# A change to a kernel

A Trainium2 kernel in raw Bass. Each change is traced through the code before it is run; then its result is given, and at the end why.

## The inputs

From the reference program:

~~~python
kernel_name = 'mk_lm_tower_d2_tok_ids2048_r4_48239a'
~~~

The reference program's inputs, by name, type and shape:

~~~text
x: int32 [8, 256]
L0_tok_Wq: float32 [4, 512, 128]
L0_tok_Wk: float32 [4, 512, 128]
L0_attn_Wr: float32 [2048, 512]
L0_attn_Wk: float32 [2048, 512]
L0_attn_Wv: float32 [2048, 512]
L0_attn_Wo: float32 [512, 2048]
L0_attn_time_decay: float32 [16, 128]
L0_attn_time_first: float32 [16, 128]
L0_attn_time_mix_k: float32 [1, 1, 512]
L0_attn_time_mix_v: float32 [1, 1, 512]
L0_attn_time_mix_r: float32 [1, 1, 512]
L0_ffn_w1: float32 [2048, 512]
L0_ffn_b1: float32 [2048]
L0_ffn_w2: float32 [512, 2048]
L0_ffn_b2: float32 [512]
L1_attn_Wq: float32 [512, 2048]
L1_attn_Wk: float32 [512, 2048]
L1_attn_Wv: float32 [512, 2048]
L1_attn_Wo: float32 [2048, 512]
L1_ffn_lut: float32 [16]
L1_ffn_gate_idx: int32 [1376, 512]
L1_ffn_up_idx: int32 [1376, 512]
L1_ffn_down_idx: int32 [512, 1376]
~~~

## The kernel

This version passes the check below. Parts that the changes do not touch are left out, as marked.

~~~python
from contextlib import ExitStack
import concourse.bass as bass
from concourse import mybir
ALU = mybir.AluOpType
ACT = mybir.ActivationFunctionType
AX = mybir.AxisListType
F32 = mybir.dt.float32
F16 = mybir.dt.float16
BF16 = mybir.dt.bfloat16
I32 = mybir.dt.int32
I16 = mybir.dt.int16
P = 128
B, S, D = 8, 256, 512
KT = D // P
NTOK = B * S
NT = NTOK // P
CH = 512
NC = NTOK // CH
TPC = CH // P
LAYERS = 4
# ... lines 21 to 23 left out
PW = 2048
EPS = 1e-5
SCALE = float(P) ** -0.5
RG = 2
# ... lines 28 to 45 left out
C_MR, C_MK, C_MV, C_DECAY, C_FIRST, C_B1, C_LUT = 0, 4, 8, 12, 28, 44, 60
N_PAR = 76
K_ID, K_MASK, K_IOTA, K_ROW, K_PET, K_PE = 0, 128, 256, 260, 772, 1796
N_CONST = K_PE + 2 * D
PASSES = ((0, 0), (0, 1), (1, 0))
def build(nc, a):
    with ExitStack() as ctx:
        def sb(name, shape, dt):
            return ctx.enter_context(nc.sbuf_tensor(name, shape, dt))
        def sem(name):
            return ctx.enter_context(nc.semaphore(name))
        h = sb("h", [P, NT, D], F32)
        planes = sb("planes", [P, 6, KT * NTOK], F16)
        wa = sb("wa", [P, 16384], F16)
        stg = sb("stg", [P, 2, PW], F32)
        ident = sb("ident", [P, P], F32)
        identb = sb("identb", [P, P], BF16)
        maskb = sb("maskb", [P, P], BF16)
        par = sb("par", [P, N_PAR], F32)
        mixc = sb("mixc", [P, 12], F32)
# ... lines 66 to 68 left out
        lutx = sb("lutx", [P, 8], I32)
        stat = sb("stat", [P, TPC, 6], F32)
        mv = sb("mv", [P, NT, 2], F32)
        rstd = sb("rstd", [P, NT], F32)
        half = sb("half", [P, TPC], F32)
        wsum = sb("wsum", [P, 8], F32)
        wsc = sb("wsc", [P, 8], F32)
# ... lines 76 to 79 left out
        ps = ctx.enter_context(nc.psum_tensor("ps", [P, 8, 512], F32))
        dec_dram = a["glu_dec"]
        def w32(at, n):
            return work[:, at:at + n]
        def w16(at, n):
            return work[:, at:at + n // 2].bitcast(F16)
# ... lines 86 to 106 stand in the diff
        to_ps, to_hi, to_free = sem("to_ps"), sem("to_hi"), sem("to_free")
        tow_done = sem("tow_done")
        ln_stat, ln_rstd, ln_x_ready, ln_T, ln_hi, ln_done = (sem(x) for x in ("ln_stat", "ln_rstd", "ln_x_ready", "ln_T", "ln_hi", "ln_done"))
        mix_tmp, mix_y, mix_hi, mix_lo = sem("mix_tmp"), sem("mix_y"), sem("mix_hi"), sem("mix_lo")
        r_ps, k2_ps, v_ps = sem("r_ps"), sem("k2_ps"), sem("v_ps")
        r_sb, k_sb, kv_sb, scan_done, s_sb, o32_sb, o_hi, o_lo = (sem(x) for x in ("r_sb", "k_sb", "kv_sb", "scan_done", "s_sb", "o32_sb", "o_hi", "o_lo"))
        wo_ps, wo_acc = sem("wo_ps"), sem("wo_acc")
        idx_in, dec_out = sem("idx_in"), sem("dec_out")
        par_cur = sem("par_cur")
        h_ps, g32, g_hi, g_lo = sem("h_ps"), sem("g32"), sem("g_hi"), sem("g_lo")
        mv_ps, mv_hi, mv_lo, mo_ps, mo_hi, mo_lo, mw_ps, mw_acc = (sem(x) for x in ("mv_ps", "mv_hi", "mv_lo", "mo_ps", "mo_hi", "mo_lo", "mw_ps", "mw_acc"))
        ga_ps, up_ps, silu_sb, prod_sb, gl_hi, gl_lo = (sem(x) for x in ("ga_ps", "up_ps", "silu_sb", "prod_sb", "gl_hi", "gl_lo"))
        out_sem = sem("out_sem")
        tick = sem("tick")
        te, ve, se, ge = nc.tensor, nc.vector, nc.scalar, nc.gpsimd
        def wait_apart(eng, which, value):
            eng.wait_ge(which, value)
            eng.sem_inc(tick, 1)
# ... lines 125 to 131 left out
        def halves(slot, piece, n=PW):
            at = piece * 2 * PW
            return [slot[:, at:at + n], slot[:, at + PW:at + PW + n]]
        def pe_project(u, bank, done, w, x):
            for kt in range(KT):
                for n, (i, j) in enumerate(PASSES):
                    mm = te.matmul(ps[:, bank, :], w(i, kt), x(j, kt), start=(kt == 0 and n == 0),
                                   stop=(kt == KT - 1 and n == 2))
            mm.then_inc(done, 1)
        def pe_scores(pe, u):
            pe.wait_ge(q_split, u + 1)
            pe.wait_ge(k_split, u + 1)
            for b in range(2):
# ... lines 145 to 152 left out
                mm = te.matmul(second[:, P:S], identb[:, :], maskb[:, :], start=False, stop=True)
            mm.then_inc(scored, 1)
        def pe_transpose_probs(pe, u):
            pe.wait_ge(probs, u + 1)
            for b in range(2):
                for i in range(3):
                    at = b * 384 + i * P
                    mm = te.transpose(ps[:, 4 + b, i * P:i * P + P], prob[:, at:at + P], ident[:, :])
            mm.then_inc(pT_ps, 1)
        def act_q(act, u):
            act.wait_ge(q_ps, u + 1)
            se.activation(qs[0], ps[:, 0, :], ACT.Copy, scale=SCALE).then_inc(q_hi, 1)
        def act_k(act, u):
            act.wait_ge(k_ps, u + 1)
            se.activation(ks[0], ps[:, 1, :], ACT.Copy).then_inc(k_hi, 1)
        def dve_q(dve, u):
            dve.wait_ge(q_hi, u + 1)
            ve.scalar_tensor_tensor(qs[1], ps[:, 0, :], SCALE, qs[0], ALU.mult, ALU.subtract).then_inc(q_split, 1)
        def dve_k(dve, u):
            dve.wait_ge(k_hi, u + 1)
            ve.tensor_tensor(ks[1], ps[:, 1, :], ks[0], ALU.subtract).then_inc(k_split, 1)
        def dve_max(dve, u):
            dve.wait_ge(scored, u + 1)
            ve.tensor_reduce(nmax[:, 0:2], ps[:, 2, 0:S].rearrange("p (b k) -> p b k", b=2), AX.X, ALU.max, negate=True)
            ve.tensor_reduce(nmax[:, 2:4], ps[:, 3, :].rearrange("p (b k) -> p b k", b=2), AX.X, ALU.max, negate=True).then_inc(row_max, 1)
        def act_exp(act, u):
            act.wait_ge(row_max, u + 1)
            for b in range(2):
                se.activation(prob[:, b * 384:b * 384 + P], ps[:, 2, b * P:b * P + P], ACT.Exp,
                              bias=nmax[:, b:b + 1], accum_out=rsum[:, b:b + 1])
                last = se.activation(prob[:, b * 384 + P:b * 384 + 384], ps[:, 3, b * S:b * S + S], ACT.Exp,
                                     bias=nmax[:, 2 + b:3 + b], accum_out=rsum[:, 2 + b:3 + b])
            last.then_inc(exps, 1)
        def dve_norm(dve, u):
# ... lines 187 to 189 left out
            for b in range(2):
                x = prob[:, b * 384:b * 384 + P]
                ve.tensor_scalar(x, x, rinv[:, b:b + 1], None, ALU.mult)
                x = prob[:, b * 384 + P:b * 384 + 384]
                last = ve.tensor_scalar(x, x, rinv[:, 2 + b:3 + b], None, ALU.mult)
            last.then_inc(probs, 1)
        pT_view = ps[:, 4:6, 0:384]
        def act_pT(act, u):
            act.wait_ge(pT_ps, u + 1)
            se.activation(pT[0].rearrange("p (b k) -> p b k", b=2), pT_view, ACT.Copy).then_inc(pT_hi, 1)
        def dve_pT(dve, u):
            dve.wait_ge(pT_hi, u + 1)
# ... lines 202 to 207 stand in the diff
                if isinstance(l, int):
                    return wa[:, at + l * 1024:at + l * 1024 + P]
                return wa[:, bass.ds(l * 1024 + at, P)]
            pe_project(u, bank, done, w, lambda j, kt: tokT[j][:, kt, c * CH:c * CH + CH])
# ... lines 212 to 217 stand in the diff
                pe.wait_ge(to_free, (96 + 4 * c + n + 1) if last_layer else u * 8 + n + 1)
                if kind == "T":
# ... lines 220 to 229 stand in the diff
                    k0 = c * TPC + 2 * b
# ... lines 231 to 248 stand in the diff
            chain(ins)
            for j in range(TPC):
                ins = ve.bn_aggr(mv[:, c * TPC + j, :], stat[:, j, :])
            chain(ins)
            ve.tensor_scalar(rstd[:, c * TPC:c * TPC + TPC], mv[:, c * TPC:c * TPC + TPC, 1], EPS, None, ALU.add).then_inc(ln_stat, 1)
        def ln_pool_chunk(pool, f, c):
            pool.wait_ge(ln_stat, 4 * f + c + 1)
            r = rstd[:, c * TPC:c * TPC + TPC]
            ge.tensor_tensor(r, r, half[:, :], ALU.pow).then_inc(ln_rstd, 1)
        def ln_dve_x(dve, f, c, j):
            e = 16 * f + 4 * c + j
            tt = c * TPC + j
            if j == 0:
# ... lines 262 to 268 stand in the diff
            pe.wait_ge(ln_x_ready, e + 1)
# ... lines 270 to 276 stand in the diff
            tt = c * TPC + j
            act.wait_ge(ln_T, e + 1)
            src = ln_bank(e).rearrange("p (k t) -> p k t", k=KT)
            se.activation(tokT[0][:, :, tt * P:tt * P + P], src, ACT.Copy).then_inc(ln_hi, 1)
        def ln_dve_lo(dve, f, c, j):
            e = 16 * f + 4 * c + j
            tt = c * TPC + j
            dve.wait_ge(ln_hi, e + 1 - 16)
            src = ln_bank(e).rearrange("p (k t) -> p k t", k=KT)
            ve.tensor_tensor(tokT[1][:, :, tt * P:tt * P + P], src, tokT[0][:, :, tt * P:tt * P + P],
                             ALU.subtract).then_inc(ln_done, 1)
        def ln_chunk(eng, part, f, c):
            for j in range(TPC):
                part(eng, f, c, j)
        def last_pair(eng, p, pairs):
            return eng.If(p > pairs - 2)
        def first_pair(eng, p):
            return eng.If(p < 1)
        O_RW, O_FF, O_GL = 0, 4 * NC * R_GROUPS, 4 * NC * (R_GROUPS + F_GROUPS)
        def out_tile(pe, n, bank, pairs):
            pe.wait_ge(wo_acc, n + 1)
            for m, (x, y) in enumerate(pairs):
                mm = te.matmul(ps[:, bank, :], x, y, start=(m == 0), stop=(m == len(pairs) - 1))
            mm.then_inc(wo_ps, 1)
        def accumulate(dve, n, bank, tt):
            dve.wait_ge(wo_ps, n + 5)
            ve.tensor_tensor(h[:, tt, :], ps[:, bank, :], h[:, tt, :], ALU.add).then_inc(wo_acc, 1)
# ... lines 304 to 310 stand in the diff
        o_buf = w32(2052, 512)
        oT = [[[w16(2564 + ((par_ * 2 + m) * 2 + i) * 256, 512) for i in range(2)] for m in range(RG)] for par_ in range(2)]
        D0 = 2564 + 8 * 256
        dec_idx = w32(D0, DEC).bitcast(I32)
        dec_v = w32(D0 + DEC, 8 * DEC).rearrange("p (j n) -> p j n", j=8)
        dec_m = [work[:, D0 + 9 * DEC + i * DEC // 2:D0 + 9 * DEC + (i + 1) * DEC // 2].bitcast(I16) for i in range(3)]
        assert D0 + 10.5 * DEC <= WORK
        def rw_w(slot, what, i, kt, m):
            at = (what % 2) * 1024 + kt * RG * P + m * P
            return halves(slot, what // 2)[i][:, at:at + P]
        def rw_wo(slot, i, m):
            at = 1024 + m * D
            return halves(slot, 1)[i][:, at:at + D]
        WR_RW = LAYERS
# ... lines 325 to 343 left out
        def rw_pe_proj(pe, p, s):
            g, c = s // 4, s % 4
            slot = weight_slot("rwkv", g)
            if c == 0:
                pe.wait_ge(w_ready, p * 4 + WR_RW + 2 * g + 2)
            for m in range(RG):
# ... lines 350 to 354 left out
                for what, done in ((0, r_ps), (1, k2_ps), (2, v_ps)):
                    for kt in range(KT):
                        for z, (i, j) in enumerate(PASSES):
                            mm = te.matmul(ps[:, 3 * m + what, :], rw_w(slot, what, i, kt, m),
                                           mix[what][j][:, kt, c * CH:c * CH + CH], start=(kt == 0 and z == 0),
                                           stop=(kt == KT - 1 and z == 2))
                    mm.then_inc(done, 1)
# ... lines 362 to 383 left out
        def rw_dve(dve, p, s, m):
# ... lines 385 to 397 left out
            for b in range(2):
                ins = ve.tensor_tensor_scan(s_buf[:, b, 1:257], w, kv_buf[:, b, 1:257], 0.0, ALU.mult, ALU.add)
# ... lines 400 to 409 left out
        def dec_block(dve, p, i):
# ... lines 411 to 419 left out
            lut = par[:, C_LUT:C_LUT + 16].bitcast(I32)
# ... lines 421 to 434 left out
            for b, n in ((0, 4), (1, 2), (2, 1)):
                pairs = dec_v[:, 0:8:8 // (2 * n), :].rearrange("p (n two) c -> p n two c", two=2)
                mask = dec_m[b].rearrange("p (n c) -> p n c", n=1).to_broadcast([P, n, DEC])
                ins = ve.copy_predicated(pairs[:, :, 0, :], mask, pairs[:, :, 1, :])
# ... lines 439 to 452 left out
        def split(pool, k, before, dst, nth, n=PW):
# ... lines 454 to 460 left out
        def ff_pe_proj(pe, p, s):
# ... lines 462 to 465 left out
            for m in range(4):
# ... lines 467 to 469 left out
                for kt in range(KT):
                    at = kt * CH + m * P
                    for x in range(2):
                        mm = te.matmul(ps[:, m, :], slot[:, at:at + P], tokT[x][:, kt, c * CH:c * CH + CH],
# ... lines 474 to 519 left out
        MU = LAYERS * NC
        vT = [[planes[:, 4, (q * 2 + i) * 2048:(q * 2 + i) * 2048 + 2048].rearrange("p (t d) -> p t d", t=TPC) for i in range(2)] for q in range(2)]
        oH = [[[planes[:, 5, ((q * 4 + j) * 2 + i) * 512:((q * 4 + j) * 2 + i) * 512 + 512] for i in range(2)] for j in range(4)] for q in range(2)]
        VB, OB, FB = 7, 6, 7
# ... lines 524 to 532 left out
        def mo_v(pe, p, s, j):
# ... lines 534 to 540 left out
            tt = c * TPC + j
            for kt in range(KT):
                for z, (x, y) in enumerate(PASSES):
                    mm = te.matmul(ps[:, VB, :], tokT[x][:, kt, tt * P:tt * P + P], halves(slot, 2)[y][:, kt * CH:kt * CH + CH],
# ... lines 545 to 548 left out
        def mo_out(pe, p, s, tt, prev_slot):
# ... lines 550 to 553 left out
            for z, (x, y) in enumerate(pairs):
                mm = te.matmul(ps[:, FB, :], x, y, start=(z == 0), stop=(z == len(pairs) - 1))
            mm.then_inc(mw_ps, 1)
        def mo_pv(pe, p, s, j):
            u = mo_u(p, s, j)
            pe.wait_ge(pT_split, u + 1)
            for b in range(2):
# ... lines 561 to 563 left out
                for z, (x, y) in enumerate(PASSES):
                    mm = te.matmul(ps[:, OB, b * S + P:b * S + S], vT[s % 2][x][:, 2 * b + 1, j * P:j * P + P],
# ... lines 566 to 622 left out
        def mo_dve(dve, p, s, j, nround, nstep, rcond, scond):
# ... lines 624 to 639 left out
            ve.tensor_tensor(oH[s % 2][j][1], ps[:, OB, :], oH[s % 2][j][0], ALU.subtract).then_inc(mo_lo, 1)
# ... lines 641 to 647 left out
        def gl_pe_proj(pe, t):
            g, c = GL_T[t]
            slot = weight_slot("glu", g)
            if c == 0:
                pe.wait_ge(w_ready, WR_GL + 3 * g + 3)
            for m in range(G_TILES[g]):
# ... lines 654 to 656 left out
                W = G_TILES[g] * P
                for piece, done in ((0, ga_ps), (1, up_ps)):
                    bank = 2 * (n % 2) + piece
                    for kt in range(KT):
                        for z, (i, j) in enumerate(PASSES):
                            at = kt * W + m * P
                            mm = te.matmul(ps[:, bank, :], halves(slot, piece)[i][:, at:at + P],
                                           tokT[j][:, kt, c * CH:c * CH + CH], start=(kt == 0 and z == 0),
                                           stop=(kt == KT - 1 and z == 2))
                    mm.then_inc(done, 1)
# ... lines 667 to 676 left out
        def gl_act(act, t):
            g, c = GL_T[t]
            for m in range(G_TILES[g]):
# ... lines 680 to 683 left out
                se.activation(sg_buf[n % 2], ps[:, 2 * (n % 2), :], ACT.Silu).then_inc(silu_sb, 1)
# ... lines 685 to 687 left out
                se.activation(hT[t % 2][m][0], sg_buf[n % 2], ACT.Copy).then_inc(gl_hi, 1)
        def gl_dve(dve, t):
            g, c = GL_T[t]
            for m in range(G_TILES[g]):
                n = gl_base(t) + m
                dve.wait_ge(silu_sb, n + 1)
                dve.wait_ge(up_ps, n + 1)
# ... lines 695 to 705 stand in the diff
            src = ln_bank(e).rearrange("p (k t) -> p k t", k=KT)
            se.activation(xT32[:, :, b, at:at + P], src, ACT.Copy).then_inc(ln_done, 1)
        def mix_ops(c):
            return [(12 * c + 3 * kt + w, kt, w) for kt in range(KT) for w in range(3)]
        def mix_pool(pool, c):
            for e, kt, w in mix_ops(c):
                if e % 12 == 0:
                    pool.wait_ge(ln_done, 4 * c + 4)
                if e >= 2:
                    pool.wait_ge(mix_y, e - 1)
                col = (0, 4, 8)[w] + kt
                ge.tensor_scalar(mix_t[e % 2].rearrange("p (b t) -> p b t", b=2), xT32[:, kt, :, 0:256],
                                 mixc[:, col:col + 1], 0.0, ALU.mult, ALU.add).then_inc(mix_tmp, 1)
# ... lines 719 to 748 stand in the diff
            tok_out_mm(pe, u, c, isinstance(l, int) and l == LAYERS - 1)
        def tok_act(act, l, c, nxt):
            u = l * 4 + c
            last = isinstance(l, int) and l == LAYERS - 1
# ... lines 753 to 758 stand in the diff
                se.activation(tok_dst(c, n, 0), ps[:, 6 + n % 2, :], ACT.Copy).then_inc(to_hi, 1)
            if not last:
                out(0), out(1)
            if nxt is not None:
                act_exp(act, u + 1)
# ... lines 764 to 776 stand in the diff
                dve_q(dve, u + 1)
                dve_k(dve, u + 1)
# ... lines 779 to 784 stand in the diff
                    dve.wait_ge(to_ps, 96 + 4 * c + n + 1)
                    ve.tensor_copy(h[:, c * TPC + i, :], ps[:, 6 + n % 2, :]).then_inc(to_free, 1)
                else:
                    dve.wait_ge(to_hi, u * 8 + n + 1)
                    ve.tensor_tensor(tok_dst(c, n, 1), ps[:, 6 + n % 2, :], tok_dst(c, n, 0), ALU.subtract).then_inc(to_free, 1)
            n_out = 4 if last else 8
            for n in range(n_out // 2):
                out(n)
            if nxt is not None:
# ... lines 794 to 803 stand in the diff
            with eng.Fori(0, pairs) as p:
                for s in range(8):
                    if s < 7:
                        nxt(eng, p, s + 1)
                    else:
                        with eng.If(p < pairs - 1):
                            nxt(eng, p + 1, 0)
                    own(eng, p, s)
        row = setup32[:, 0:D]
        peT = setup32[:, D:D + KT * S].rearrange("p (k t) -> p k t", k=KT)
        pe_rows = setup32[:, D + KT * S:D + KT * S + 2 * D].rearrange("p (a d) -> p a d", a=2)
# ... lines 815 to 836 stand in the diff
            for i in range(2 * F_GROUPS):
                if i < 2:
                    sp.wait_ge(w_ready, LAYERS - 1 + i)
                else:
                    sp.wait_ge(abs_done, i - 1)
                sp.dma_start(stg[:, i % 2, :], a["ff_w"][i]).then_inc(stg_full[i % 2], 16)
            for i in range(4):
                if i < 2:
                    sp.wait_ge(abs_done, 2 * F_GROUPS - 1 + i)
                else:
                    sp.wait_ge(w_ready, WR_RW + i - 1)
                sp.dma_start(stg[:, i % 2, :], a["rw_w"][i]).then_inc(stg_full[i % 2], 16)
            sp.wait_ge(mix_lo, 12 * NC)
            sp.dma_start(dec_idx, a["glu_idx"][:, 0:DEC]).then_inc(idx_in, 16)
            with sp.Fori(0, RW_PAIRS) as p:
                def rw_piece(k):
                    wait_apart(sp, w_ready, p * 4 + WR_RW + 4 + k - 1)
                    with last_pair(sp, p, RW_PAIRS):
                        sp.dma_start(stg[:, k % 2, :], a["ff_w"][k]).then_inc(stg_full[k % 2], 16)
                    with sp.If(p < RW_PAIRS - 1):
                        sp.dma_start(stg[:, k % 2, :], a["rw_w"][bass.ds(at_most(p * 4 + 4 + k, 2 * R_GROUPS - 1), 1)].rearrange("a p n -> (a p) n")).then_inc(stg_full[k % 2], 16)
# ... lines 858 to 873 left out
            sp.dma_start(b2row, a["b2"]).then_inc(b2_in, 16)
            with sp.Fori(2, F_GROUPS) as q:
                for k in range(2):
                    wait_apart(sp, w_ready, q * 2 + WR_FF + k - 1)
                    sp.dma_start(stg[:, k, :], a["ff_w"][bass.ds(q * 2 + k, 1)].rearrange("a p n -> (a p) n")).then_inc(stg_full[k], 16)
            with sp.Fori(0, 2 * M_GROUPS) as q:
                for k in range(2):
                    wait_apart(sp, w_ready, q * 2 + WR_MO + k - 1)
                    sp.dma_start(stg[:, k, :], a["mo_w"][bass.ds(q * 2 + k, 1)].rearrange("a p n -> (a p) n")).then_inc(stg_full[k], 16)
            sp.wait_ge(dec_out, 16 * DEC_BLOCKS + 16)
            at = 0
            for i in range(9):
                n = (G_WIDTH if i % 3 < 2 else D_WIDTH)[i // 3]
                sp.wait_ge(w_ready, WR_GL + i - 1)
                sp.dma_start(stg[:, i % 2, 0:n], dec_dram[:, at:at + n]).then_inc(stg_full[i % 2], 16)
                at += n
            for c in range(NC):
                sp.wait_ge(wo_acc, 2 + O_GL + 4 * (2 * NC + c) + 4)
                sp.dma_start(a["out"][:, c * TPC:c * TPC + TPC, :], h[:, c * TPC:c * TPC + TPC, :]).then_inc(out_sem, 16)
# ... lines 893 to 913 stand in the diff
                ternary(pool, k, P_FF // 2 + g, k, dst, 2 * g + k)
            with pool.Fori(0, RW_PAIRS) as p:
                for s in range(8):
                    rw_pool(pool, p, s)
                    if s >= 5:
                        with last_pair(pool, p, RW_PAIRS):
                            ln_pool_chunk(pool, 1, s - 5)
                    if s in (1, 2):
                        with pool.If(p > 0):
                            pool.wait_ge(wo_ps, p * 32 + 4)
                            rw_split(1, p, s - 1)
                    if s in (5, 6):
                        with pool.If(p < RW_PAIRS - 1):
                            pool.wait_ge(wo_ps, p * 32 + 20)
                            rw_split(0, p + 1, s - 5)
# ... lines 929 to 951 left out
            gl_w(0)
            for c in range(NC):
                ln_pool_chunk(pool, 3, c)
            gl_w(1)
            pool.wait_ge(wo_ps, O_GL + 20)
# ... lines 957 to 979 stand in the diff
                    if s < 7:
                        rw_act(act, p, s + 1)
                    else:
                        with act.If(p < RW_PAIRS - 1):
                            rw_act(act, p + 1, 0)
            ln_chunk(act, ln_act, 1, 0)
            ff_act(act, 0, 0)
            ln_chunk(act, ln_act, 1, 1)
            with act.Fori(0, FF_PAIRS) as p:
                for s in range(8):
                    if s < 7:
                        ff_act(act, p, s + 1)
                        if s < 2:
                            with first_pair(act, p):
                                ln_chunk(act, ln_act, 1, s + 2)
# ... lines 995 to 1008 left out
            for t in range(len(GL_T)):
                gl_act(act, t)
                if t < NC - 1:
                    ln_chunk(act, ln_act, 3, t + 1)
        @block.vector
        def _(dve):
            k = [0]
            def chain(ins):
                k[0] += 1
                ins.then_inc(dve_chain, 1)
                dve.wait_ge(dve_chain, k[0])
            ve.memset(ones, 1.0).then_inc(to_free, 2)
            ve.memset(wsum[:, :], 0.0).then_inc(wo_ps, 4)
            ve.memset(half[:, :], -0.5).then_inc(wo_acc, 2)
            ve.memset(rsum[:, :], 0.0).then_inc(dec_out, 16)
# ... lines 1024 to 1072 stand in the diff
            dve.wait_ge(act_chain, 2)
            for m in range(RG):
                rw_dve(dve, 0, 0, m)
            with dve.Fori(0, RW_PAIRS) as p:
                for s in range(8):
                    for m in range(RG):
# ... lines 1079 to 1105 left out
            with dve.Fori(0, FF_PAIRS) as p:
                for s in range(8):
# ... lines 1108 to 1118 left out
                    if s >= 4:
                        with first_pair(dve, p):
                            dve.wait_ge(b2_in, 16)
                            dve.wait_ge(wo_acc, 2 + O_FF + 4 * (s + 1))
                            for tt in range((s - 4) * TPC, (s - 3) * TPC):
                                ins = ve.tensor_tensor(h[:, tt, :], h[:, tt, :], b2row, ALU.add)
                            ins.then_inc(b2_added, 1)
                            dve.wait_ge(b2_added, s - 3)
# ... lines 1127 to 1147 left out
            ln_chunk(dve, ln_dve_lo, 3, 0)
            dve.wait_ge(mw_acc, 8 + 64)
            ln_dve_chunk(dve, 3, 3, chain)
            ln_chunk(dve, ln_dve_x, 3, 1)
            for t in range(len(GL_T)):
                gl_dve(dve, t)
                if t < NC - 1:
                    ln_chunk(dve, ln_dve_lo, 3, t + 1)
                if t < NC - 2:
                    ln_chunk(dve, ln_dve_x, 3, t + 2)
                if t > 0:
                    for j in range(TPC):
                        accumulate(dve, O_GL + 4 * (t - 1) + j, 6 + j % 2, GL_T[t - 1][1] * TPC + j)
            for j in range(TPC):
# ... lines 1162 to 1169 stand in the diff
            tower(pe, tok_pe)
# ... lines 1171 to 1182 stand in the diff
            ff_pe_proj(pe, 0, 0)
            ln_chunk(pe, ln_pe, 1, 1)
            def ff_pe_next(pe, p, s):
                if 1 <= s < NC:
                    with first_pair(pe, p):
                        pe.wait_ge(ln_done, 16 + 4 * (s + 1))
                ff_pe_proj(pe, p, s)
                if 1 <= s < NC - 1:
                    with first_pair(pe, p):
                        ln_chunk(pe, ln_pe, 1, s + 1)
            steps8(pe, FF_PAIRS, ff_pe_out, ff_pe_next)
            ln_chunk(pe, ln_pe, 2, 0)
            pe.wait_ge(ln_done, 36)
# ... lines 1196 to 1202 left out
            pe.wait_ge(ln_done, 48)
# ... lines 1204 to 1208 left out
            pe.wait_ge(ln_done, 52)
            gl_pe_proj(pe, 0)
            ln_chunk(pe, ln_pe, 3, 1)
            for t in range(len(GL_T)):
                if t < len(GL_T) - 1:
                    if t + 1 < NC:
                        pe.wait_ge(ln_done, 48 + 4 * (t + 2))
# ... lines 1216 to 1219 left out
def kernel(**inputs):
# ... lines 1221 to 1224 left out
    W = {k: np.asarray(v) for k, v in inputs.items()}
# ... lines 1226 to 1233 left out
    tok_w = np.stack([flat(rows(W["L0_tok_Wq"][i], P), rows(W["L0_tok_Wk"][i], P)) for i in range(LAYERS)])
# ... lines 1235 to 1249 left out
    parts, at = [], 0
# ... lines 1251 to 1256 left out
    par = flat(cols(W["L0_attn_time_mix_r"]), cols(W["L0_attn_time_mix_k"]), cols(W["L0_attn_time_mix_v"]),
# ... lines 1258 to 1262 left out
    enc = np.zeros((S, D), f)
# ... lines 1264 to 1266 left out
    consts = np.concatenate([
        np.eye(P, dtype=f), np.where(i[None, :] > i[:, None], f(-1e30), f(0)),
        (i[:, None] + P * np.arange(KT)[None, :]).astype(f),
        np.broadcast_to(np.arange(D, dtype=f), (P, D)), flat(rows(enc.T, S)), flat(rows(enc, D))], axis=1)
# ... lines 1271 to 1283 left out
~~~

## The check

Each version is built for the chip and then run in the instruction-level simulator with its race detector on. The run must end, and the outputs must be finite and agree with the reference within bounds. A version can fail by a data race, a semaphore race, a deadlock, NaN or inf, wrong values, a read of memory that it has not written, or a refusal by the build. The simulator fills memory that was never written with NaN and refuses most reads of bytes that still belong to an earlier tile.

## Change 1, to the kernel above

~~~diff
--- before.py
+++ after.py
@@ -86,21 +86,23 @@
         def act_T(plane):
             return planes[:, plane, :].rearrange("p (k t) -> p k t", k=KT)
         tokT = [act_T(0), act_T(1)]
-        encR = [planes[:, 2 + i, :].rearrange("p (t d) -> p t d", t=NT) for i in range(2)]
+        def encR(half_, tt):
+            at = (tt % TPC) * NTOK + (tt // TPC) * CH
+            return planes[:, 2 + half_, at:at + D]
         setup32 = planes[:, 4:6, :].rearrange("p a b -> p (a b)").bitcast(F32)
         qs = [w16(i * 256, CH) for i in range(2)]
         ks = [w16(512 + i * 256, CH) for i in range(2)]
         prob = w32(1024, 768)
         pT = [w16(1792 + i * 384, 768) for i in range(2)]
         b2row = w32(5382, 512)
-        tok_tmp = [w32(2560 + i * 512, 512) for i in range(2)]
-        consts_in, b2_in, b2_added = sem("consts_in"), sem("b2_in"), sem("b2_added")
+        tok_tmp = [w32(2560 + i * 512, 512) for i in range(4)]
+        consts_in, rest_in, b2_in, b2_added = sem("consts_in"), sem("rest_in"), sem("b2_in"), sem("b2_added")
         stg_full = [sem(f"stg_full{i}") for i in range(2)]
         setup_done, abs_done, wsum_ps, scale_done = sem("setup_done"), sem("abs_done"), sem("wsum_ps"), sem("scale_done")
         w_ready = sem("w_ready")
         dve_chain, act_chain, pool_chain = sem("dve_chain"), sem("act_chain"), sem("pool_chain")
         dec_chain = sem("dec_chain")
-        enc32, enc_hi, enc_lo = sem("enc32"), sem("enc_hi"), sem("enc_lo")
+        enc32, enc_hi, enc_lo, enc_lo_rows = sem("enc32"), sem("enc_hi"), sem("enc_lo"), sem("enc_lo_rows")
         q_ps, k_ps, q_hi, k_hi, q_split, k_split = (sem(x) for x in ("q_ps", "k_ps", "q_hi", "k_hi", "q_split", "k_split"))
         scored, row_max, exps, inv_sum, probs = (sem(x) for x in ("scored", "row_max", "exps", "inv_sum", "probs"))
         pT_ps, pT_hi, pT_split = sem("pT_ps"), sem("pT_hi"), sem("pT_split")
@@ -202,6 +204,10 @@
             ve.tensor_tensor(pT[1].rearrange("p (b k) -> p b k", b=2), pT_view,
                              pT[0].rearrange("p (b k) -> p b k", b=2), ALU.subtract).then_inc(pT_split, 1)
         def tok_project(pe, l, u, c, q, bank, done):
+            if q == 0:
+                pe.wait_ge(enc_lo, 4 * (c + 1))
+                if c == 0:
+                    pe.wait_ge(w_ready, l + 1)
             base = 8192
             def w(i, kt):
                 at = base + i * 4096 + q * 512 + kt * P
@@ -212,6 +218,7 @@
         TOK_OUT = [("T", i) for i in range(KT)] + [("R", i) for i in (1, 0, 3, 2)]
         def tok_out_mm(pe, u, c, last_layer):
             pe.wait_ge(pT_split, u + 1)
+            pe.wait_ge(enc_lo_rows, 4 * (c + 1))
             outs = TOK_OUT[4:] if last_layer else TOK_OUT
             for n, (kind, i) in enumerate(outs):
                 bank = 6 + n % 2
@@ -220,10 +227,10 @@
                     for b in range(2):
                         k0 = c * TPC + 2 * b
                         for m, (x, y) in enumerate(PASSES):
-                            te.matmul(ps[:, bank, b * S:b * S + S], encR[x][:, k0, i * P:i * P + P],
+                            te.matmul(ps[:, bank, b * S:b * S + S], encR(x, k0)[:, i * P:i * P + P],
                                       pT[y][:, b * 384:b * 384 + S], start=(m == 0), stop=False)
                         for m, (x, y) in enumerate(PASSES):
-                            mm = te.matmul(ps[:, bank, b * S + P:b * S + S], encR[x][:, k0 + 1, i * P:i * P + P],
+                            mm = te.matmul(ps[:, bank, b * S + P:b * S + S], encR(x, k0 + 1)[:, i * P:i * P + P],
                                            pT[y][:, b * 384 + S:b * 384 + 384], start=False, stop=(m == 2))
                 else:
                     b, late = i // 2, i % 2
@@ -231,18 +238,21 @@
                     terms = [(k0, P if late else 0)] + ([(k0 + 1, S)] if late else [])
                     for z, (kk, at) in enumerate(terms):
                         for m, (x, y) in enumerate(PASSES):
-                            mm = te.matmul(ps[:, bank, :], pT[y][:, b * 384 + at:b * 384 + at + P], encR[x][:, kk, :],
+                            mm = te.matmul(ps[:, bank, :], pT[y][:, b * 384 + at:b * 384 + at + P], encR(x, kk),
                                            start=(z == 0 and m == 0), stop=(z == len(terms) - 1 and m == 2))
                 mm.then_inc(to_ps, 1)
         def tok_dst(c, n, half_):
             kind, i = TOK_OUT[n]
             if kind == "T":
                 return tokT[half_][:, i, c * CH:c * CH + CH]
-            return encR[half_][:, c * TPC + i, :]
+            return encR(half_, c * TPC + i)
         def ln_x(e):
-            return w32((1536 if e < 16 else 5382) + e % 4 * 512, 512)
+            if e < 16:
+                x = planes[:, 4 + e % 4 // 2, :].bitcast(F32).rearrange("p (k t) -> p k t", k=KT)
+                return x[:, 2 * (e % 2):2 * (e % 2) + 2, (NTOK - CH) // 2:NTOK // 2]
+            return w32(5382 + e % 4 * 512, 512).rearrange("p (k t) -> p k t", k=2)
         def ln_bank(e):
-            return ps[:, 4 + e % 2, :]
+            return ps[:, (6 if e < 16 else 4) + e % 2, :]
         def ln_dve_chunk(dve, f, c, chain):
             for j in range(TPC):
                 ins = ve.bn_stats(stat[:, j, :], h[:, c * TPC + j, :])
@@ -262,7 +272,7 @@
                 dve.wait_ge(ln_rstd, 4 * f + c + 1)
             if e >= 4:
                 dve.wait_ge(ln_T, e - 3)
-            ve.tensor_scalar(ln_x(e), h[:, tt, :], mv[:, tt, 0:1], rstd[:, tt:tt + 1], ALU.subtract,
+            ve.tensor_scalar(ln_x(e), h[:, tt, :].rearrange("p (k t) -> p k t", k=2), mv[:, tt, 0:1], rstd[:, tt:tt + 1], ALU.subtract,
                              ALU.mult).then_inc(ln_x_ready, 1)
         def ln_pe(pe, f, c, j):
             e = 16 * f + 4 * c + j
@@ -270,7 +280,7 @@
             if e >= 2:
                 pe.wait_ge(ln_done, e - 1)
             for kt in range(KT):
-                mm = te.transpose(ln_bank(e)[:, kt * P:kt * P + P], ln_x(e)[:, kt * P:kt * P + P], ident[:, :])
+                mm = te.transpose(ln_bank(e)[:, kt * P:kt * P + P], ln_x(e)[:, kt // 2, kt % 2 * P:kt % 2 * P + P], ident[:, :])
             mm.then_inc(ln_T, 1)
         def ln_act(act, f, c, j):
             e = 16 * f + 4 * c + j
@@ -304,7 +314,7 @@
         mix = [[act_T(2 * i), act_T(2 * i + 1)] for i in range(3)]
         xT32 = w32(3584, 4 * 514).rearrange("p (k b t) -> p k b t", k=KT, b=2)
         mix_t = [w32(5640 + i * 512, 512) for i in range(2)]
-        mix_out = [w32(i * 512, 512) for i in range(2)]
+        mix_out = [w32(at, 512) for at in (2560, 3072, 6664)]
         r_buf, k_buf = w32(0, 512), w32(512, 512)
         kv_buf = w32(1024, 514).rearrange("p (b t) -> p b t", b=2)
         s_buf = w32(1538, 514).rearrange("p (b t) -> p b t", b=2)
@@ -695,11 +705,11 @@
                 ve.tensor_tensor(sg_buf[n % 2], sg_buf[n % 2], ps[:, 2 * (n % 2) + 1, :], ALU.mult).then_inc(prod_sb, 1)
                 dve.wait_ge(gl_hi, n + 1)
                 ve.tensor_tensor(hT[t % 2][m][1], sg_buf[n % 2], hT[t % 2][m][0], ALU.subtract).then_inc(gl_lo, 1)
-        def mix_act_copy(act, c, j):
-            e = 4 * c + j
+        def mix_act_copy(act, f, c, j):
+            e = 16 * f + 4 * c + j
             act.wait_ge(ln_T, e + 1)
             if c == 0 and j == 0:
-                act.wait_ge(setup_done, 2)
+                act.wait_ge(setup_done, 1)
             if c > 0 and j == 0:
                 act.wait_ge(mix_y, 12 * c)
             b, at = j // 2, 1 + (j % 2) * P
@@ -719,30 +729,35 @@
         def mix_dve(dve, c):
             for e, kt, w in mix_ops(c):
                 dve.wait_ge(mix_tmp, e + 1)
-                if e >= 2:
-                    dve.wait_ge(mix_lo, e - 1)
+                if e >= 3:
+                    dve.wait_ge(mix_lo, e - 2)
                 col = (C_MR, C_MK, C_MV)[w] + kt
-                ve.scalar_tensor_tensor(mix_out[e % 2].rearrange("p (b t) -> p b t", b=2), xT32[:, kt, :, 1:257],
+                ve.scalar_tensor_tensor(mix_out[e % 3].rearrange("p (b t) -> p b t", b=2), xT32[:, kt, :, 1:257],
                                         par[:, col:col + 1], mix_t[e % 2].rearrange("p (b t) -> p b t", b=2),
                                         ALU.mult, ALU.add).then_inc(mix_y, 1)
-                if e % 12 > 0:
-                    mix_dve_lo(dve, e - 1)
+                if e % 12 > 1:
+                    mix_dve_lo(dve, e - 2)
+            mix_dve_lo(dve, 12 * c + 10)
+            mix_dve_lo(dve, 12 * c + 11)
         def mix_dst(e, i):
             c, r = e // 12, e % 12
             return mix[r % 3][i][:, r // 3, c * CH:c * CH + CH]
         def mix_dve_lo(dve, e):
             dve.wait_ge(mix_hi, e + 1)
-            ve.tensor_tensor(mix_dst(e, 1), mix_out[e % 2], mix_dst(e, 0), ALU.subtract).then_inc(mix_lo, 1)
+            ve.tensor_tensor(mix_dst(e, 1), mix_out[e % 3], mix_dst(e, 0), ALU.subtract).then_inc(mix_lo, 1)
         def mix_act(act, c):
             for e, kt, w in mix_ops(c):
                 act.wait_ge(mix_y, e + 1)
-                se.activation(mix_dst(e, 0), mix_out[e % 2], ACT.Copy).then_inc(mix_hi, 1)
+                se.activation(mix_dst(e, 0), mix_out[e % 3], ACT.Copy).then_inc(mix_hi, 1)
         TOK_HALF = 4
         def tok_pe(pe, l, c, nxt):
             u = l * 4 + c
             if nxt is not None:
                 tok_project(pe, nxt[0], u + 1, nxt[1], 0, 0, q_ps)
                 tok_project(pe, nxt[0], u + 1, nxt[1], 1, 1, k_ps)
+            if isinstance(l, int) and c > 0:
+                ln_chunk(pe, ln_pe, 0, c - 1)
+                pe.wait_ge(ln_done, 4 * c)
             pe_transpose_probs(pe, u)
             if nxt is not None:
                 pe_scores(pe, u + 1)
@@ -753,6 +768,8 @@
             if nxt is not None:
                 act_q(act, u + 1)
                 act_k(act, u + 1)
+            if last and c > 0:
+                ln_chunk(act, mix_act_copy, 0, c - 1)
             act_pT(act, u)
             def out(n):
                 act.wait_ge(to_ps, u * 8 + n + 1)
@@ -764,13 +781,15 @@
             if not last:
                 for n in range(2, 8):
                     out(n)
-            if c % 2:
-                k = c // 2
+            if last and c > 0:
+                mix_act(act, c - 1)
+            if c < 2:
+                k = c
                 act.wait_ge(stg_full[k], l * 16 + 16 * (P_ABS // 2 + 1))
                 se.activation(stg[:, k, :], stg[:, k, :], ACT.Abs, accum_out=wabs(l, k)).then_inc(abs_done, 1)
         def wabs(l, k):
             return wsum[:, k * 4 + l:k * 4 + l + 1] if isinstance(l, int) else wsum[:, bass.ds(l + k * 4, 1)]
-        def tok_dve(dve, l, c, nxt):
+        def tok_dve(dve, l, c, nxt, chain):
             u = l * 4 + c
             last = isinstance(l, int) and l == LAYERS - 1
             if nxt is not None:
@@ -779,6 +798,8 @@
             dve_pT(dve, u)
             if nxt is not None:
                 dve_max(dve, u + 1)
+            if last and c > 0:
+                mix_dve(dve, c - 1)
             def out(n):
                 if last:
                     i = TOK_OUT[4 + n][1]
@@ -794,10 +815,19 @@
                 dve_norm(dve, u + 1)
             for n in range(n_out // 2, n_out):
                 out(n)
-        def tower(eng, body):
+            if last:
+                dve.wait_ge(to_free, 2 + 96 + 4 * (c + 1))
+                ln_dve_chunk(dve, 0, c, chain)
+                ln_chunk(dve, ln_dve_x, 0, c)
+        def tower(eng, body, encode=None, before_last=None):
             with eng.Fori(0, LAYERS - 1) as l:
                 for c in range(NC):
                     body(eng, l, c, (l, c + 1) if c < NC - 1 else (l + 1, 0))
+                    if c == 0 and encode is not None:
+                        with first_pair(eng, l):
+                            encode(NC - 1)
+            if before_last is not None:
+                before_last()
             for c in range(NC):
                 body(eng, LAYERS - 1, c, (LAYERS - 1, c + 1) if c < NC - 1 else None)
         def steps8(eng, pairs, own, nxt):
@@ -815,22 +845,25 @@
         tok_cols = setup32[:, 2560:2560 + NTOK].bitcast(I32)
         tok_rows_i = setup32[:, 4608:4624].bitcast(I32)
         tok_rows = setup32[:, 4624:4640]
-        ones = setup32[:, 4640:4768]
+        ones = w32(7200, P)
         mask32 = work[:, 6000:6132]
         iota = work[:, 6128:6132]
         def enc_dst(e, half_):
             c, n = e // 8, e % 8
-            return tokT[half_][:, n, c * CH:c * CH + CH] if n < 4 else encR[half_][:, c * TPC + n - 4, :]
+            return tokT[half_][:, n, c * CH:c * CH + CH] if n < 4 else encR(half_, c * TPC + n - 4)
         block = ctx.enter_context(nc.Block())
         @block.sync
         def _(sp):
             sp.dma_start(mask32, a["consts"][:, P:P + 132]).then_inc(consts_in, 16)
-            sp.dma_start(setup32[:, 0:2560], a["consts"][:, K_ROW:K_ROW + 2560]).then_inc(consts_in, 16)
-            sp.dma_start(tok_cols, a["tok_cols"]).then_inc(consts_in, 16)
-            sp.dma_start(tok_rows_i, a["tok_rows"]).then_inc(consts_in, 16)
-            sp.dma_start(ident[:, :], a["consts"][:, 0:P]).then_inc(consts_in, 16)
-            sp.dma_start(par[:, :], a["par"]).then_inc(consts_in, 16)
-            for i in range(LAYERS):
+            sp.dma_start(setup32[:, 0:1536], a["consts"][:, K_ROW:K_ROW + 1536]).then_inc(consts_in, 16)
+            sp.dma_start(tok_cols[:, 0:CH], a["tok_cols"][:, 0:CH]).then_inc(consts_in, 16)
+            sp.dma_start(stg[:, 0, 0:1024], a["tok_w"][0]).then_inc(stg_full[0], 16)
+            sp.dma_start(setup32[:, 1536:2560], a["consts"][:, K_ROW + 1536:K_ROW + 2560]).then_inc(rest_in, 16)
+            sp.dma_start(tok_rows_i, a["tok_rows"]).then_inc(rest_in, 16)
+            sp.dma_start(ident[:, :], a["consts"][:, 0:P]).then_inc(rest_in, 16)
+            sp.dma_start(par[:, :], a["par"]).then_inc(rest_in, 16)
+            sp.dma_start(tok_cols[:, CH:NTOK], a["tok_cols"][:, CH:NTOK]).then_inc(rest_in, 16)
+            for i in range(1, LAYERS):
                 if i >= 2:
                     sp.wait_ge(w_ready, i - 1)
                 sp.dma_start(stg[:, i % 2, 0:1024], a["tok_w"][i]).then_inc(stg_full[i % 2], 16)
@@ -893,21 +926,27 @@
             sp.wait_ge(out_sem, 16 * NC)
         @block.gpsimd
         def _(pool):
-            for i in range(LAYERS):
+            def tok_split(i):
                 split(pool, i % 2, i // 2, [wa[:, 8192 + x * 4096 + i * 1024:8192 + x * 4096 + i * 1024 + 1024] for x in range(2)], i, 1024)
+            def enc_low_rows(c):
+                for n in range(TPC):
+                    e = 8 * c + 4 + n
+                    pool.wait_ge(enc_hi, e + 1)
+                    ge.tensor_tensor(enc_dst(e, 1), tok_tmp[e % 4], enc_dst(e, 0), ALU.subtract).then_inc(enc_lo_rows, 1)
+            tok_split(0), enc_low_rows(0), enc_low_rows(1), tok_split(1)
+            enc_low_rows(2), enc_low_rows(3), tok_split(2), tok_split(3)
             def rw_split(g, pp, k):
                 slot = weight_slot("rwkv", g)
                 idx = pp * 4 + 2 * (g % 2) + k if not isinstance(pp, int) else 4 * pp + 2 * (g % 2) + k
                 before = P_RW // 2 + pp * 2 + (g % 2) if isinstance(pp, int) else pp * 2 + (P_RW // 2 + g % 2)
                 split(pool, k, before, halves(slot, k), WR_RW + idx if isinstance(pp, int) else idx + WR_RW)
-            rw_split(0, 0, 0), rw_split(0, 0, 1)
-            pool.wait_ge(q_ps, MU)
+            for c in range(NC):
+                ln_pool_chunk(pool, 0, c)
+                mix_pool(pool, c)
+                if c == 0:
+                    rw_split(0, 0, 0), rw_split(0, 0, 1)
             pool.wait_ge(k_ps, MU)
             rw_split(1, 0, 0), rw_split(1, 0, 1)
-            for c in range(NC):
-                ln_pool_chunk(pool, 0, c)
-            for c in range(NC):
-                mix_pool(pool, c)
             def ffn_piece(g, k):
                 pool.wait_ge(scale_done, 1)
                 dst = weight_slot("ffn", g)[:, k * PW:k * PW + PW]
@@ -957,23 +996,21 @@
             gl_w(2)
         @block.scalar
         def _(act):
-            def enc(e):
-                act.wait_ge(enc32, e + 1)
-                se.activation(enc_dst(e, 0), tok_tmp[e % 2], ACT.Copy).then_inc(enc_hi, 1)
-            for e in range(32):
-                enc(e)
+            def encode(c):
+                for e in range(8 * c, 8 * c + 8):
+                    act.wait_ge(enc32, e + 1)
+                    se.activation(enc_dst(e, 0), tok_tmp[e % 4], ACT.Copy).then_inc(enc_hi, 1)
+            encode(0), encode(1)
             act_q(act, 0)
             act_k(act, 0)
+            encode(2)
             act_exp(act, 0)
-            tower(act, tok_act)
-            act.wait_ge(setup_done, 1)
+            tower(act, tok_act, encode)
+            ln_chunk(act, mix_act_copy, 0, NC - 1)
+            mix_act(act, NC - 1)
             se.activation(wtmp[:, :], par[:, C_DECAY:C_DECAY + HEADS], ACT.Exp).then_inc(act_chain, 1)
             act.wait_ge(act_chain, 1)
             se.activation(wdec[:, :], wtmp[:, :], ACT.Exp, scale=-1.0).then_inc(act_chain, 1)
-            for c in range(NC):
-                for j in range(TPC):
-                    mix_act_copy(act, c, j)
-                mix_act(act, c)
             rw_act(act, 0, 0)
             with act.Fori(0, RW_PAIRS) as p:
                 for s in range(8):
@@ -1024,49 +1061,49 @@
             ve.memset(stat[:, :, :], 0.0).then_inc(dec_chain, 1)
             ve.memset(mv[:, :, :], 0.0).then_inc(mw_ps, 8)
             ve.memset(rstd[:, :], 0.0).then_inc(mw_acc, 8)
-            dve.wait_ge(consts_in, 96)
-            lut = par[:, C_LUT:C_LUT + 16].bitcast(I32).rearrange("p (j b) -> p j b", b=2)
-            ve.tensor_tensor(lutx[:, :], lut[:, :, 0], lut[:, :, 1], ALU.bitwise_xor)
-            ve.tensor_copy(identb[:, :], ident[:, :])
-            ve.tensor_copy(maskb[:, :], mask32[:, 0:P])
-            ve.tensor_scalar(mixc[:, :], par[:, 0:12], -1.0, 1.0, ALU.mult, ALU.add).then_inc(setup_done, 1)
-            chain(ve.tensor_copy(tok_rows, tok_rows_i))
+            def setup():
+                dve.wait_ge(rest_in, 80)
+                lut = par[:, C_LUT:C_LUT + 16].bitcast(I32).rearrange("p (j b) -> p j b", b=2)
+                ve.tensor_tensor(lutx[:, :], lut[:, :, 0], lut[:, :, 1], ALU.bitwise_xor)
+                ve.tensor_copy(identb[:, :], ident[:, :])
+                ve.tensor_copy(maskb[:, :], mask32[:, 0:P])
+                ve.tensor_scalar(mixc[:, :], par[:, 0:12], -1.0, 1.0, ALU.mult, ALU.add)
+                chain(ve.tensor_copy(tok_rows, tok_rows_i))
             def enc_low(e):
                 dve.wait_ge(enc_hi, e + 1)
-                ve.tensor_tensor(enc_dst(e, 1), tok_tmp[e % 2], enc_dst(e, 0), ALU.subtract).then_inc(enc_lo, 1)
-            for e in range(32):
-                c, n = e // 8, e % 8
-                if e >= 2:
-                    dve.wait_ge(enc_lo, e - 1)
-                if n < 4:
-                    for b in range(2):
-                        ins = ve.scalar_tensor_tensor(tok_tmp[e % 2][:, b * S:b * S + S], tok_cols[:, c * CH + b * S:c * CH + b * S + S],
-                                                      iota[:, n:n + 1], peT[:, n, :], ALU.is_equal, ALU.add)
-                else:
-                    tt = c * TPC + n - 4
-                    ins = ve.scalar_tensor_tensor(tok_tmp[e % 2], row, tok_rows[:, tt:tt + 1], pe_rows[:, tt % 2, :],
-                                                  ALU.is_equal, ALU.add)
-                ins.then_inc(enc32, 1)
-                if e > 0:
-                    enc_low(e - 1)
-            enc_low(31)
+                ve.tensor_tensor(enc_dst(e, 1), tok_tmp[e % 4], enc_dst(e, 0), ALU.subtract).then_inc(enc_lo, 1)
+            def encode(c):
+                for e in range(8 * c, 8 * c + 8):
+                    n = e % 8
+                    if e == 4:
+                        setup()
+                    if e >= 4:
+                        dve.wait_ge(enc_lo if n >= 4 else enc_lo_rows, (e - 4) // 8 * 4 + (e - 4) % 4 + 1)
+                    if n < 4:
+                        for b in range(2):
+                            ins = ve.scalar_tensor_tensor(tok_tmp[e % 4][:, b * S:b * S + S], tok_cols[:, c * CH + b * S:c * CH + b * S + S],
+                                                          iota[:, n:n + 1], peT[:, n, :], ALU.is_equal, ALU.add)
+                    else:
+                        tt = c * TPC + n - 4
+                        ins = ve.scalar_tensor_tensor(tok_tmp[e % 4], row, tok_rows[:, tt:tt + 1], pe_rows[:, tt % 2, :],
+                                                      ALU.is_equal, ALU.add)
+                    ins.then_inc(enc32, 1)
+                    if 0 < n < 5:
+                        enc_low(e - 1)
+            dve.wait_ge(consts_in, 48)
+            encode(0), encode(1)
             dve_q(dve, 0)
             dve_k(dve, 0)
+            encode(2)
             dve_max(dve, 0)
             dve_norm(dve, 0)
-            tower(dve, tok_dve)
+            tower(dve, lambda *x: tok_dve(*x, chain), encode,
+                  lambda: ve.memset(xT32[:, :, :, 0:1], 0.0).then_inc(setup_done, 1))
+            mix_dve(dve, NC - 1)
             dve.wait_ge(wsum_ps, 1)
             chain(ve.tensor_reduce(wsc[:, 0:2], ps[:, 6, 0:8].rearrange("p (w g) -> p w g", w=2), AX.X, ALU.add))
             chain(ve.tensor_scalar(wsc[:, 2:4], wsc[:, 0:2], 1.0 / (FF * D), 1e-8, ALU.mult, ALU.max))
             ve.reciprocal(wsc[:, 4:6], wsc[:, 2:4]).then_inc(scale_done, 1)
-            ve.memset(xT32[:, :, :, 0:1], 0.0).then_inc(setup_done, 1)
-            for c in range(NC):
-                ln_dve_chunk(dve, 0, c, chain)
-            for c in range(NC):
-                for j in range(TPC):
-                    ln_dve_x(dve, 0, c, j)
-                mix_dve(dve, c)
-                mix_dve_lo(dve, 12 * c + 11)
             for b in range(2):
                 for x in (kv_buf, s_buf):
                     ins = ve.memset(x[:, b, 0:1], 0.0)
@@ -1162,8 +1199,6 @@
                 accumulate(dve, O_GL + 44 + j, 6 + j % 2, 12 + j)
         @block.tensor
         def _(pe):
-            pe.wait_ge(enc_lo, 32)
-            pe.wait_ge(w_ready, LAYERS)
             tok_project(pe, 0, 0, 0, 0, 0, q_ps)
             tok_project(pe, 0, 0, 0, 1, 1, k_ps)
             pe_scores(pe, 0)
@@ -1171,12 +1206,10 @@
             pe.wait_ge(abs_done, 2 * F_GROUPS)
             pe.wait_ge(to_free, 2 + 96 + 16)
             te.matmul(ps[:, 6, 0:8], ones, wsum[:, :], start=True, stop=True).then_inc(wsum_ps, 1)
-            for c in range(NC):
-                for j in range(TPC):
-                    ln_pe(pe, 0, c, j)
-            pe.wait_ge(mix_lo, 48)
-            pe.wait_ge(ln_done, 16)
+            ln_chunk(pe, ln_pe, 0, NC - 1)
+            pe.wait_ge(mix_lo, 12)
             rw_pe_proj(pe, 0, 0)
+            pe.wait_ge(mix_lo, 12 * NC)
             steps8(pe, RW_PAIRS, rw_pe_out, rw_pe_proj)
             ln_chunk(pe, ln_pe, 1, 0)
             pe.wait_ge(ln_done, 20)
~~~

### Trace

1. Hunks in order.
   - `encR` becomes a function, chunk-column layout in planes 2 and 3. `tok_tmp` goes from 2 to 4 buffers. New semaphores are `rest_in` and `enc_lo_rows`.
   - `tok_project` gains waits on `enc_lo` and `w_ready`; `tok_out_mm` gains one on `enc_lo_rows`.
   - `ln_x` for e < 16 moves to planes 4 and 5, `ln_bank` to banks 6 and 7.
   - `mix_out` gets three buffers; `mix_dve` runs two behind; `mix_act_copy` waits `setup_done` 1.
   - `tok_pe`, `tok_act` and `tok_dve` take LN and mix work in the last layer. The abs step moves from odd c to `c < 2`.
   - `tower` gains `encode` and `before_last`.
   - `ones` moves to `w32(7200, P)`. The sync loads are split. The Pool queue is reordered with `enc_low_rows`. The scalar and vector encode loops are split by chunk. PE's initial waits go.

2. Is the new `encR` layout a clean match? `at = (tt % TPC) * NTOK + (tt // TPC) * CH`. tt = 0 gives 0, tt = 5 gives 2048+512 = 2560, tt = 15 gives 6144+1536 = 7680, ending at 8192 = KT*NTOK. Chunk c holds exactly the columns of `mix[1]` chunk c, so the early mix of chunk c-1 touches only chunk c-1. Its reads by PE end before `to_free`, before LN of that chunk. Closed.

3. Are the setup bytes present before use? `consts_in` 48 is three DMAs: mask with iota, `setup32[:, 0:1536]` (row 0:512, peT 512:1536), and tok_cols 0:512. Encode e = 0..3 reads just those. At e = 4, `setup()` waits `rest_in` 80, five DMAs: pe_rows, tok_rows_i, ident, par and the remaining tok_cols. The totals equal the full counts, which the Trainium skill's DMA page requires before data may be taken as landed. Closed.

4. `tok_tmp` reuse. e = 4 waits `enc_lo` 0+0+1 = 1, and `enc_low(0)` was issued at n = 1. e = 7 waits 4, and `enc_low(3)` was issued at n = 4. e = 8 waits `enc_lo_rows` 1, Pool's e = 4. e = 31 waits `enc_lo` 3*4+3+1 = 16, and `enc_low(27)` was issued at e = 28. The vector queue itself does not block. The buffers end at 4608, below iota at 6128. Closed.

5. `ones` at 7200..7328: `mix_out[2]` is 6664..7176 and `mix_t` ends at 6664, so neither overlaps. Size: `ln_x` for e >= 16 already reaches 5382+2048 = 7430. Closed.

6. Last-layer mix at c = 1. Scalar order: act_q, act_k, `mix_act_copy` of chunk 0, act_pT, act_exp, mix_act of chunk 0. Vector order: dve_q, dve_k, dve_pT, dve_max, `mix_dve(0)`. Scalar's exp needs only dve_max, issued before the mix. PE runs `ln_pe` chunk 0, then waits `ln_done` 4 before writing banks 6 and 7 again. `mix_dve` at e = 3 waits `mix_lo` 1, issued at e = 2. No cycle appears in this part.

7. `ln_x` for e < 16 uses fp32 columns 768..1024 of planes 4 and 5, which are fp16 columns 1536..2048, chunk 3 only. Mixes of chunks 0 to 2 write below 1536. The chunk 3 mix follows the chunk 3 transposes through `ln_T`. Closed.

8. Does the moved abs step suit the new Pool order? Scalar, layer 0, c = 0: `if c < 2: k = c; act.wait_ge(stg_full[k], l * 16 + 16 * (P_ABS // 2 + 1))`. The value of `P_ABS` is left out, but the loads into slot 0 are tok_w 0 (16), tok_w 2 (32) and ff_w 0 (48). The abs sums must read ff_w 0 in the passing code, so the wait is 48.

9. Who brings 48? SP issues ff_w 0 after `sp.wait_ge(w_ready, LAYERS - 1 + i)`, that is `w_ready` 3 at i = 0. Among the printed lines nothing gives `w_ready` an initial credit; the vector memsets credit other names. The body of `split` is left out, but SP's own waits count one per split: piece 2 waits 1, piece 3 waits 2. So 3 needs `tok_split(2)`.

10. When does Pool reach `tok_split(2)`? The code is `tok_split(0), enc_low_rows(0), enc_low_rows(1), tok_split(1)`, then `enc_low_rows(2), enc_low_rows(3), tok_split(2), tok_split(3)`. `enc_low_rows(3)` first waits `enc_hi >= 29` (e = 28). Pool stops there with `w_ready` = 2.

11. Who raises `enc_hi` to 29? Only scalar's `encode(c)`. Before the tower it runs chunks 0, 1 and 2, which give 24. Chunk 3 comes from `tower(act, tok_act, encode)`: in `tower`, `body(eng, l, c, ...)` runs first, and only then `if c == 0 and encode is not None: ... encode(NC - 1)`. So scalar must finish `tok_act` for l = 0, c = 0, including the abs wait at its end, before encoding chunk 3.

12. Does something else open this ring? Scalar waits `stg_full[0]` 48; SP waits `w_ready` 3; Pool waits `enc_hi` 29; scalar holds the encode that gives 29. The scalar sequencer takes its stream in order, so the encode behind its wait is not reached. Under the old code all 32 encodings preceded the tower and Pool split all four weights at once, so the ring did not exist. The cycle closes on every schedule, in the first trip.

13. Could a fault come earlier? Up to there PE does project 0 after `enc_lo` 4 and `w_ready` 1, scores, unit 1 projection after `enc_lo` 8, and `tok_out_mm` after `enc_lo_rows` 4, which Pool reached. Scalar's earlier waits of that body (q_ps, k_ps, pT_ps, to_ps, row_max) are met. No race or unwritten read shows before the stall.

14. Ranking: the ring of steps 8 to 12 is certain and early, while nothing else traced stays open. The forecast is a hang in layer 0, chunk 0.

Verdict before the run: it deadlocks (chance of passing: 4 in 100).

### Result

The version deadlocked.

~~~text
DeadlockException: Deadlock detected!
simulate(): machine quiescent with 21 timeline(s) still parked — deadlock:
  core 0 I-1268: parked on SemWait { wait: SyncWait { sync_type: semaphore, id: 104, ant_name: Some("stg_full0"), wait_mode: sem_ge_reg, wait_value: None, wait_reg: Some("Activation_tmp_1264") }, receive_overhead_ns: 4 }
  core 0 I-3319: parked on SemWait { wait: SyncWait { sync_type: semaphore, id: 116, ant_name: Some("enc_hi"), wait_mode: sem_ge_imm, wait_value: Some(25), wait_reg: None }, receive_overhead_ns: 7 }
  core 0 I-540: parked on SemWait { wait: SyncWait { sync_type: semaphore, id: 116, ant_name: Some("enc_hi"), wait_mode: sem_ge_imm, wait_value: Some(29), wait_reg: None }, receive_overhead_ns: 35 }
[cut]
~~~

## Trying a fix

Steps 8 to 12 hold: `stg_full0` is scalar's parked abs wait, `enc_hi` 25 vector's `enc_low(24)`, 29 Pool's `enc_low_rows(3)`. Both sums must follow `encode(3)` yet precede last-layer chunk 2, so c = 1. Separately, chunk 3's transposes overwrite the `wsum` product in bank 6.

~~~diff
--- before.py
+++ after.py
@@ -784,8 +784,8 @@
             if last and c > 0:
                 mix_act(act, c - 1)
-            if c < 2:
-                k = c
-                act.wait_ge(stg_full[k], l * 16 + 16 * (P_ABS // 2 + 1))
-                se.activation(stg[:, k, :], stg[:, k, :], ACT.Abs, accum_out=wabs(l, k)).then_inc(abs_done, 1)
+            if c == 1:
+                for k in range(2):
+                    act.wait_ge(stg_full[k], l * 16 + 16 * (P_ABS // 2 + 1))
+                    se.activation(stg[:, k, :], stg[:, k, :], ACT.Abs, accum_out=wabs(l, k)).then_inc(abs_done, 1)
         def wabs(l, k):
             return wsum[:, k * 4 + l:k * 4 + l + 1] if isinstance(l, int) else wsum[:, bass.ds(l + k * 4, 1)]
@@ -1206,6 +1206,7 @@
             pe.wait_ge(abs_done, 2 * F_GROUPS)
             pe.wait_ge(to_free, 2 + 96 + 16)
+            ln_chunk(pe, ln_pe, 0, NC - 1)
+            pe.wait_ge(ln_done, 16)
             te.matmul(ps[:, 6, 0:8], ones, wsum[:, :], start=True, stop=True).then_inc(wsum_ps, 1)
-            ln_chunk(pe, ln_pe, 0, NC - 1)
             pe.wait_ge(mix_lo, 12)
             rw_pe_proj(pe, 0, 0)
~~~

At c = 1 scalar has encoded chunk 3, so Pool can reach `tok_split(3)`. In the last layer both sums precede `mix_act(1)`, so Pool's `rw_split(0, 0, 1)` can finish before `mix_pool(1)`; sums at c = 1 and 2 would close a ring there. The `wsum` product now follows the last scalar read of bank 6 at `ln_done` 16, and vector reads it after `wsum_ps`. Left-out waits and `split` remain the risk. Chance of passing: 84 in 100.

The patched version passed the check.

The pass bears out both hunks together; neither was run alone, and the patched version was not run on a chip. It cures the ring. It gives up the slot 0 sum at c = 0, and `pe.wait_ge(ln_done, 16)` holds the first `rw_pe_proj` behind chunk 3's copies. "Both sums must follow `encode(3)`" holds only for Pool's present order: `tok_split(2)` could instead go before `enc_low_rows(2)`.

## Why change 1 failed

The deciding rule comes from the code: each engine takes its waits in program order, and three waits form a ring across scalar, SP and Pool. Before the change, no encoding stood behind an abs wait and no split behind an encoding. The semaphores alone close the ring, so a chip would hang too (not run).

The second fault has its own rule, also from the code: a PSUM result lasts only until the next write to its bytes, so its reader must come before that write. Before the change `ln_bank` used banks 4 and 5 for this pass, and Vector reduced `ps[:, 6, 0:8]` before `ln_dve_x` of any chunk. The change moved the transposes into banks 6 and 7 and put the reduce after `mix_dve(dve, NC - 1)`.

The trace in hindsight. The forecast was right, by the real cause. Steps 8 to 12 decided it, and they hold. Steps 8 and 9 rested on the left-out `P_ABS` and the body of `split`; the parked waits agree with both, though the printed part of the message shows neither the value scalar waits for nor SP's wait.

The trace missed a second fault, hidden behind the stall (no run showed it by itself). In the failing version PE writes the `wsum` product to bank 6, then `ln_chunk(pe, ln_pe, 0, NC - 1)` transposes into banks 6 and 7, while Vector reads bank 6 only after `mix_dve(dve, NC - 1)`, which needs `ln_done` 16. The sums would be overwritten first. The patched version lacks it: the product is written after those transposes and after `ln_done` 16.

To carry over. When part of an up-front loop is moved behind another step on one queue, follow every wait in that step back through the loader and the other queues, to see whether any of them needs the moved part.
